# A change to a kernel

A Trainium2 kernel in raw Bass for eight cores. Each change is traced through the code before it is run; then its result is given, and at the end why.

## The inputs

From the reference program:

~~~python
kernel_name = 'mk_sandwich_d1_jaxref_1024_da26eb'
def setup_inputs(seed: int = 0):
    np.random.seed(seed)
    _w = jnp.asarray
    def _L0_attn_setup():
        import jax, jax.numpy as jnp
        import numpy as np
        import math
        EMB = 1024
        HEADS = 16
        W_STD = 0.02
        key = jax.random.key(seed)
        kx, kk, kq, kv, ku = jax.random.split(key, 5)
        b, t, e = (2, 2048, EMB)
        x = jax.random.normal(kx, (b, t, e), dtype=jnp.float32)
        Wk = jax.random.normal(kk, (e, e), dtype=jnp.float32) * W_STD
        Wq = jax.random.normal(kq, (e, e), dtype=jnp.float32) * W_STD
        lim = 1.0 / math.sqrt(e)
        Wv = jax.random.uniform(kv, (e, e), dtype=jnp.float32, minval=-lim, maxval=lim)
        Wu = jax.random.uniform(ku, (e, e), dtype=jnp.float32, minval=-lim, maxval=lim)
        bu = jnp.zeros((e,), dtype=jnp.float32)
        return {'x': x, 'Wk': Wk, 'Wq': Wq, 'Wv': Wv, 'Wu': Wu, 'bu': bu}
    _L0_attn_in = _L0_attn_setup()
    def _L0_ffn_setup():
        import jax, jax.numpy as jnp
        import numpy as np
        R = 64
        key = jax.random.key(seed)
        k1, k2, k3 = jax.random.split(key, 3)
        B, S, D_IN, D_OUT = (8, 4096, 1024, 1024)
        x = jax.random.normal(k1, (B, S, D_IN), dtype=jnp.float32)
        weight = jax.random.normal(k2, (D_OUT, D_IN), dtype=jnp.float32) * (1.0 / np.sqrt(D_IN))
        disha = jax.random.normal(k3, (R, D_OUT), dtype=jnp.float32) * 0.01
        return {'x': x, 'weight': weight, 'disha': disha}
    _L0_ffn_in = _L0_ffn_setup()
    _d = {
        "L0_attn_x": _L0_attn_in["x"],
        "L0_attn_Wk": _L0_attn_in["Wk"],
        "L0_attn_Wq": _L0_attn_in["Wq"],
        "L0_attn_Wv": _L0_attn_in["Wv"],
        "L0_attn_Wu": _L0_attn_in["Wu"],
        "L0_attn_bu": _L0_attn_in["bu"],
        "L0_ffn_weight": _L0_ffn_in["weight"],
        "L0_ffn_disha": _L0_ffn_in["disha"],
    }
    _x0 = _d["L0_attn_x"]
    _d["L0_attn_x"] = jax.random.normal(jax.random.fold_in(jax.random.key(seed), 1), (16, 2048, 1024), dtype=_x0.dtype)
    del _x0
    return _d
~~~

## The kernel

This version passes the check below. Parts that the changes do not touch are left out, as marked.

~~~python
import contextlib
import numpy as np
import ml_dtypes
import concourse.bass as bass
import concourse.mybir as mybir
from concourse.bass_utils import run_bass_kernel_spmd
F32 = mybir.dt.float32
BF16 = mybir.dt.bfloat16
AF = mybir.ActivationFunctionType
ALU = mybir.AluOpType
NB = 2
T = 2048
D = 1024
NTC = 16
NDC = 8
NFC = 8
NW = 4
NUN = NB * NW * NFC
NST = 16
NG = NUN * NST
NGL = NG - NFC * NST
NIT = NB * NTC
QR = 10
EPS = 1e-5
SCALE = 0.125
class Chain:
    def __init__(self, eng, sem):
        self.eng, self.sem, self.n = eng, sem, 0
    def tick(self, inst):
        inst.then_inc(self.sem, 1)
        self.n += 1
    def wait(self):
        self.eng.wait_ge(self.sem, self.n)
class Timetable:
    def __init__(self):
        self.order = []
        self.at = {}
        self.fill = [[] for _ in range(NG)]
        self.head = [[] for _ in range(4)]
        self.tail = []
        self.done = {}
        self.ends = [-9, -9]
        self.due = []
        for n in range(NG // 8 - 1):
            if n % 2 or 8 * n >= NGL:
                self.due.append((8 * n + 10, [("A", n)]))
        for tc in range(NTC):
            self.due.append((self.ln_step(tc) + 12, [("L", tc, 0), ("L", tc, 1)]))
        self.due.sort()
        for c in range(4):
            self.head[c] = [("K", 0, 0, c)]
            if c < 2:
                self.head[c] += [("Q", 0, c, 0)]
            self.head[c] += [("V", 0, 0, 2 * c), ("V", 0, 0, 2 * c + 1)]
            for g in self.head[c]:
                self.enter(g)
        for b in range(NB):
            for w in range(NW):
                self.window(b, w)
        n0 = NIT - 2
        self.tail = [("A", NG // 8 - 1), ("Y", n0, 0), ("Y", n0, 1), ("Y", n0 + 1, 0),
                     ("Y", n0 + 1, 1)]
        for g in self.tail:
            self.enter(g)
        self.services()
    def enter(self, g):
        self.at[g] = len(self.order)
        self.order.append(g)
    @staticmethod
    def step(s):
        if s < NGL:
            u, st = divmod(s, NST)
            return u, st // 8, st % 8
        sub, k = divmod(s - NGL, NST * NFC // 2)
        return NUN - NFC + k // 8, sub, k % 8
    @staticmethod
    def parts(g):
        if g[0] == "gap":
            return g[1]
        if g[0] == "K":
            return NDC - g[2]
        if g[0] == "Q":
            return g[3] + 1
        if g[0] == "A":
            return 2 if 8 * g[1] >= NGL else 4
        if g[0] in ("X", "L"):
            return 4
        return 16 if g[0] == "V" else 8
    @staticmethod
    def weight(g):
        return {"V": 0.5, "X": 0.28, "L": 0.28, "A": 0.28}.get(g[0], 1.0)
    def lay(self, groups, s0, s1):
        def attempt(rate):
            t, ends, due, out = float(s0), list(self.ends), list(self.due), []
            todo = list(groups)
            while todo or (due and due[0][0] < s1):
                if due and due[0][0] <= t:
                    now = due.pop(0)[1]
                elif todo:
                    now = [todo.pop(0)]
                else:
                    t = max(t, due[0][0])
                    continue
                for g in now:
                    if g[0] == "gap":
                        t += g[1]
                        continue
                    t = max(t, ends[-2] + 2)
                    n = self.parts(g)
                    took = max(n * self.weight(g) / rate, 1.0)
                    run = {}
                    for i in range(n):
                        run.setdefault(int(t + i * took / n), []).append(i)
                    out.append((g, run))
                    t += took
                    ends = [ends[-1], max(run)]
            return t, ends, due, out
        lo, hi = 0.5, 40.0
        for _ in range(30):
            mid = (lo + hi) / 2
            if attempt(mid)[0] > s1:
                lo = mid
            else:
                hi = mid
        _, self.ends, self.due, out = attempt(hi)
        for g, run in out:
            self.enter(g)
            for s, i in run.items():
                self.fill[s].append((g, i[0], i[-1] + 1))
            self.done[g] = max(run)
    @staticmethod
    def ln_step(tc):
        return NFC * NST * (1 + tc // 7) + 4 + 18 * (tc % 7)
    def window(self, b, w):
        wi = b * NW + w
        s0 = wi * NFC * NST
        y = [[("Y", (wi - 1) * 4 + t, h) for h in range(2)] for t in range(4)]
        x = [[("X", (wi - 1) * 4 + t, h) for h in range(2)] for t in range(4)]
        f = [[("F", (wi - 1) * 4 + t, h) for h in range(2)] for t in range(4)]
        if w == 0:
            late = [y[0], y[1] + x[0], f[0], y[2] + x[1], f[1], y[3] + x[2], f[2] + x[3],
                    [("gap", 2)] + f[3]]
            for fc in range(NFC):
                g = [("Q", b, 1, 0)] if b and fc == 0 else []
                if fc < 7:
                    g += [("K", b, fc + 1, q) for q in range(4)]
                    g += [("Q", b, 0, fc + 1), ("Q", b, 1, fc + 1)]
                p = fc // 2 + 1
                if p < 4:
                    g += [("V", b, p, 4 * (fc % 2) + i) for i in range(4)]
                if wi:
                    g += late[fc]
                lead = 5 if wi == 0 and fc == 0 else 0
                self.lay(g, s0 + fc * NST + lead, s0 + (fc + 1) * NST - 1)
        elif w < 3:
            q = [("Q", b, w + 1, fc) for fc in range(NFC)]
            self.due += [(s0 + 16 * fc - 15, [q[fc]]) for fc in range(2, NFC)]
            self.due.sort()
            self.lay([q[0], q[1]], s0, s0 + 14)
            gap = ("gap", 2)
            self.lay([*y[0], *y[1], gap, *x[0], gap, *f[0], *y[2], *x[1], gap, *f[1], *y[3], *x[2],
                      gap, *f[2], *x[3], gap, *f[3]], s0 + 15, s0 + 127)
        elif b + 1 < NB:
            gap = ("gap", 2)
            self.lay([], s0, s0 + 14)
            self.lay([*y[0], *y[1], *x[0], gap, *f[0], *y[2], *x[1], gap, *f[1], *y[3], *x[2], gap,
                      *f[2]], s0 + 15, s0 + 94)
            self.lay([*x[3]] + [("K", b + 1, 0, i) for i in range(4)] + [*f[3], ("Q", b + 1, 0, 0)]
                     + [("V", b + 1, 0, i) for i in range(8)], s0 + 94, s0 + 126)
        else:
            gap = ("gap", 2)
            n = NIT - 4
            self.lay([], s0, s0 + 14)
            yl, xl, fl = [[[(k, n + i, h) for h in range(2)] for i in range(2)] for k in "YXF"]
            self.lay([*y[0], *y[1], gap, *x[0], gap, *f[0], *y[2], *x[1], gap, *f[1], *y[3]],
                     s0 + 15, s0 + 73)
            self.lay([*x[2], gap, *f[2], *yl[0], *x[3], gap, *f[3], *yl[1], *xl[0], gap,
                      *fl[0], ("gap", 4), *xl[1], gap, *fl[1]], s0 + 74, s0 + 126)
    def services(self):
        self.dve = [[] for _ in range(NG + len(self.tail) + 1)]
        self.sp = [[] for _ in range(NG + len(self.tail) + 1)]
        self.pool = [[] for _ in range(NG + len(self.tail) + 1)]
        self.wq_order = [(b, w, fc) for b in range(NB) for w in (0, 2, 3) for fc in range(NFC)]
        chain = []
        cost = {"ev": 0.75, "norm": 0.65, "mk": 0.25, "mq": 0.25, "weff": 0.75, "La": 0.7, "Lb": 1.2, "Lc": 0.9,
                "Ya": 0.7, "Yb": 1.2, "Yc": 1.5, "Yd": 0.7, "Ye": 1.2, "Yf": 0.9, "Fa": 0.7, "Fb": 1.2,
                "Fc": 1.2, "Fd": 1.4}
        def put(s, it):
            self.sp[s].append(it)
        def drain(s, upto=None, most=1):
            while chain and (most > 0 or upto in chain):
                it = chain.pop(0)
                most -= cost[it[0]]
                self.dve[s].append(it)
                if it[0] in ("Lb", "Yb", "Ye", "Fb"):
                    self.pool[s].append(("rs", it[0], it[1]))
                if it[0] == "Fd":
                    put(min(s + 1, max(s, NG)), ("out", it[1]))
                    if it[1] + 2 < NIT:
                        put(min(s + 5, max(s, NG)), ("xo", it[1] + 2))
                elif it[0] == "Lc":
                    if it[1] + 1 < NTC:
                        put(s + 1, ("xl", it[1] + 1))
        def after(g, s):
            if g[0] == "V":
                self.dve[s].append(("ev", g))
                if g[3] == 7 and (g[2] + 2 < 4 or g[1] + 1 < NB):
                    nb, np_ = (g[1], g[2] + 2) if g[2] + 2 < 4 else (g[1] + 1, g[2] - 2)
                    self.pool[s].append(("wv", nb, np_))
            elif g[0] == "K":
                self.dve[s].append(("ev", g))
                if g[3] == 3:
                    nb, nf = (g[1], g[2] + 2) if g[2] + 2 < 8 else (g[1] + 1, g[2] - 6)
                    if nb < NB:
                        self.pool[s].append(("wk", nb, nf))
                        mask.append((s + 6, ("mk", nb, nf)))
            elif g[0] == "Q":
                self.dve[s].append(("ev", g))
                if g[2]:
                    i = self.wq_order.index((g[1], 0 if g[2] == 1 else g[2], g[3])) + 2
                    if i < len(self.wq_order):
                        self.pool[s].append(("wq", i))
                        mask.append((s + 6, ("mq", i)))
            elif g[0] == "Y":
                drain(s, ("Yc", g[1] - 1), 0)
                self.dve[s].append(("ev", g))
                chain.extend([("Ya", g[1])] if g[2] == 0 else
                             [(i, g[1]) for i in ("Yb", "Yc", "Yd", "Ye", "Yf")])
                if g[2] == 1:
                    if (g[1] + 2) // 4 == g[1] // 4 and g[1] + 2 < NIT - 2:
                        put(s + 1 if s < NG else s, ("ao", g[1] + 2))
            elif g[0] == "A":
                self.dve[s].append(("ev", g))
                u, sub, _ = self.step(8 * g[1])
                if not (8 * g[1] >= NGL and sub):
                    put(s + 1 if s < NG else s, ("ob", g[1]))
                if u % NFC == NFC - 1 and not (8 * g[1] >= NGL and sub):
                    n = u // NFC * 4 + (2 * sub if 8 * g[1] >= NGL else 0)
                    put(s + 3 if s < NG else s, ("ao", n))
                    put(s + 3 if s < NG else s, ("ao", n + 1))
            elif g[0] == "X":
                self.dve[s].append(("ev", g))
            elif g[0] == "L":
                self.dve[s].append(("ev", g))
                if g[2] == 1:
                    put(s + 1, ("ls", g[1]))
            else:
                drain(s, ("Fd", g[1] - 1), 0)
                self.dve[s].append(("ev", g))
                chain.extend([("Fa", g[1])] if g[2] == 0 else
                             [("Fb", g[1]), ("Fc", g[1]), ("Fd", g[1])])
        mask = [(0, ("mk", 0, 1)), (0, ("mq", 1)), (7, ("mk", 0, 2)), (7, ("mq", 2))]
        room = 0.0
        self.pool[0] = [("wk", 0, 2), ("wq", 2), ("wv", 0, 2)]
        for s in range(NG):
# ... lines 256 to 259 left out
                self.dve[s].append(("norm", s // 8))
            if 8 <= s < 72 and s % 4 == 0:
                self.pool[s].append(("wu" if s < 40 else "wf", (s - 8) // 4 % 8))
            if wi == 0 and fc == 7 and st < 8:
                chain.append(("weff", st))
            if wi == 1 and k == 0:
                self.sp[s].append(("xo", 0))
                self.sp[s].append(("xo", 1))
            if wi == 0 and k == 120:
                self.sp[s].append(("xl", 0))
            if 1 <= wi <= 3 and s in [self.ln_step(tc) for tc in range(NTC)]:
                tc = [self.ln_step(tc) for tc in range(NTC)].index(s)
                chain[:0] = [("La", tc), ("Lb", tc), ("Lc", tc)]
            if wi == 3 and k % 5 == 0 and k // 5 < NTC:
                put(s + 8, ("lt", k // 5))
            while mask and mask[0][0] <= s:
                self.dve[s].append(mask.pop(0)[1])
            for g, _, hi in self.fill[s]:
                if hi == self.parts(g):
                    after(g, s)
            room = min(room, 0.5) + (1.5 if k < 112 and wi % NW == 0 else 1.1 if s >= NGL else 1.0)
            had = len(self.dve[s])
            room -= sum(cost[it[0]] for it in self.dve[s])
            drain(s, None, room)
# ... lines 284 to 293 left out
        for items in self.pool:
# ... lines 295 to 297 left out
def build_nc():
    tt = Timetable()
    nc = bass.Bass("TRN2", target_bir_lowering=False)
    x_d = nc.dram_tensor("x", [NB, T, D], F32, kind="ExternalInput").ap()
    w_d = {k: nc.dram_tensor(k, [D, D], F32, kind="ExternalInput").ap()
           for k in ("wk", "wq", "wu", "wf")}
    w_d["wv"] = nc.dram_tensor("wv", [512, 2048], F32, kind="ExternalInput").ap()
    bu_d = nc.dram_tensor("bu", [1, D], F32, kind="ExternalInput").ap()
    disha_d = nc.dram_tensor("disha", [64, D], F32, kind="ExternalInput").ap()
    mku_d = nc.dram_tensor("mku", [128, 128], BF16, kind="ExternalInput").ap()
    mkl_d = nc.dram_tensor("mkl", [128, 128], BF16, kind="ExternalInput").ap()
    ln_d = nc.dram_tensor("ln_b", [T, D], BF16).ap()
    o_d = nc.dram_tensor("o_b", [2, D, 512], BF16).ap()
    out_d = nc.dram_tensor("out", [NB, T, D], F32, kind="ExternalOutput").ap()
    es = contextlib.ExitStack()
    def sb(name, shape, dt):
        return es.enter_context(nc.sbuf_tensor(name, shape, dt))
    def pst(name, n):
        return es.enter_context(nc.psum_tensor(name, [128, n], F32))
    def sem(name):
        return es.enter_context(nc.semaphore(name))
# ... lines 319 to 328 left out
    ob = [sb(f"ob{j}", [128, 512], BF16) for j in range(2)]
# ... lines 330 to 344 left out
    def fam(pfx):
        t = sb(pfx, [128, 2 * 18], F32)
        return [dict(st=t[:, 18 * j:18 * j + 12], mv=t[:, 18 * j + 12:18 * j + 14],
                     mean=t[:, 18 * j + 12:18 * j + 13], var=t[:, 18 * j + 13:18 * j + 14],
                     rstd=t[:, 18 * j + 14:18 * j + 15], nb=t[:, 18 * j + 15:18 * j + 16],
                     ve=t[:, 18 * j + 16:18 * j + 17], nm=t[:, 18 * j + 17:18 * j + 18])
                for j in range(2)]
# ... lines 352 to 362 left out
    m_wk, m_wq, d2_rdy, weff = sem("m_wk"), sem("m_wq"), sem("d2_rdy"), sem("weff")
    ld_x = [sem(f"ld_x{j}") for j in range(4)]
    ln1_st, ln1a, ln1b = sem("ln1_st"), sem("ln1a"), sem("ln1b")
    idn_v, tr_mm, tr_ev = sem("idn_v"), sem("tr_mm"), sem("tr_ev")
    st_ln = sem("st_ln")
    ln_ld1 = sem("ln_ld1")
    ones_v = sem("ones_v")
    s_mm, p_exp, av_mm, nrm = sem("s_mm"), sem("p_exp"), sem("av_mm"), sem("nrm")
    f_mm, f_ev = sem("f_mm"), sem("f_ev")
    st_ob = [sem(f"st_ob{j}") for j in range(2)]
# ... lines 373 to 380 left out
    def sync_program(e):
        def lnx_dst(tc):
            return lnxt[:].rearrange("p (dc t) -> p dc t", dc=NDC)[:, :, tc * 128:(tc + 1) * 128]
# ... lines 384 to 395 left out
        for s in range(NG + len(tt.tail) + 1):
            for it in tt.sp[s]:
                if it[0] == "ao":
                    n = it[1]
                    wi, t = divmod(n, 4)
                    if n == 0:
                        e.wait_ge(weff, 8)
                    if n >= 2:
                        e.wait_ge(f_mm, tt.at[("Y", n - 2, 1)] + 1)
                    done = 64 * (wi + 1) if wi < NB * NW - 1 else 64 * (wi + 1 + t // 2)
                    e.wait_ge(st_ob[0], done)
                    e.wait_ge(st_ob[1], done)
                    e.dma_start(aot[n % 2][:].rearrange("p (ec q) -> p ec q", ec=NDC),
                                o_d[wi % 2].rearrange("(ec p) q -> p ec q", p=128)
                                [:, :, t * 128:(t + 1) * 128]).then_inc(ld_ao[n % 2], 16)
                elif it[0] == "ob":
                    n = it[1]
                    k = a_order.index(n)
                    u, sub, _ = tt.step(8 * n)
                    wi, fc = divmod(u, NFC)
                    q0, nq = (2 * sub, 2) if 8 * n >= NGL else (0, 4)
                    e.wait_ge(f_ev, tt.at[("A", n)] + 1)
                    if fc == 0 and wi >= 2:
                        e.wait_ge(f_mm, tt.at[("Y", (wi - 2) * 4 + 3, 1)] + 1)
                    e.dma_start(o_d[wi % 2, fc * 128:(fc + 1) * 128, q0 * 128:(q0 + nq) * 128],
                                obt[k % 2][:, 0:nq * 128]).then_inc(st_ob[k % 2], 16)
                elif it[0] == "out":
                    n = it[1]
# ... lines 424 to 426 left out
                elif it[0] == "ls":
                    tc = it[1]
                    e.wait_ge(f_ev, tt.at[("L", tc, 1)] + 1)
                    e.dma_start(ln_d[tc * 128:(tc + 1) * 128, :], lnt[:]).then_inc(st_ln, 16)
                elif it[0] == "xo":
                    n = it[1]
                    if n < 2:
                        e.wait_ge(ln1a, NTC)
                    else:
                        e.wait_ge(st_out[n % 2], 16 * (n // 2))
                    e.dma_start(xt[n % 2][:], x_d[n // NTC, (n % NTC) * 128:(n % NTC + 1) * 128, :]
                                ).then_inc(ld_x[n % 2], 16)
                elif it[0] == "xl":
                    tc = it[1]
                    if tc == 0:
                        e.wait_ge(ln1a, NTC)
                    else:
                        e.wait_ge(ln1b, tc)
                    e.dma_start(xt[2][:], x_d[1, tc * 128:(tc + 1) * 128, :]).then_inc(ld_x[2], 16)
                else:
                    tc = it[1]
                    e.wait_ge(st_ln, 16 * (tc + 1))
                    if tc == 0:
                        e.wait_ge(f_mm, tt.at[("Q", 0, 3, 7)] + 1)
                    e.dma_start(lnx_dst(tc), ln_d[tc * 128:(tc + 1) * 128, :]
                                .rearrange("p (dc t) -> p dc t", dc=NDC)).then_inc(ln_ld1, 16)
        for j in range(2):
            e.wait_ge(st_out[j], 16 * NIT // 2)
    def pe_program(e):
        def s_step(s):
            u, sub, j = tt.step(s)
            b, w, fc = u // 32, (u // 8) % 4, u % 8
            ps = psS[s % 2]
            if u == 0 and sub == 0:
                e.wait_ge(f_ev, max(tt.at[("Q", 0, 0, 0)], tt.at[("K", 0, 0, (2 * j + 1) // 4)]) + 1)
            elif sub == 0 and j == 0:
                e.wait_ge(f_ev, max(tt.at[("Q", b, w, fc)], tt.at[("K", b, fc, 3)]) + 1)
            if s >= 2:
                e.wait_ge(p_exp, s - 1)
            q0 = (u % QR) * 512 + sub * 256
            for i in range(2):
                k0 = fc * T + (2 * j + i) * 128
                e.matmul(ps[:, i * 256:(i + 1) * 256], kfm[0:64, k0:k0 + 128],
                         qf[0:64, q0:q0 + 256], start=(i == 0), stop=True,
                         tile_position=(0, 0), skip_group_check=True)
                m = e.matmul(ps[:, 512 + i * 256:512 + (i + 1) * 256], kfm[64:128, k0:k0 + 128],
                             qf[64:128, q0:q0 + 256], start=(i == 0), stop=True,
                             tile_position=(64, 0), skip_group_check=True)
            m.then_inc(s_mm, 1)
        def av_step(s):
            u, sub, j = tt.step(s)
            b, w, fc = u // 32, (u // 8) % 4, u % 8
            n = s // 8
            ps, p = psO[n % 2], pt[s % 4]
            if s == 0:
                e.wait_ge(ones_v, 1)
            if j == 0 and n >= 2:
                e.wait_ge(nrm, n - 1)
            if u == 0 and sub == 0:
                e.wait_ge(f_ev, tt.at[("V", 0, 0, j)] + 1)
            elif sub == 0 and j == 0 and w == 0 and fc % 2 == 0:
                e.wait_ge(f_ev, tt.at[("V", b, fc // 2, 7)] + 1)
            e.wait_ge(p_exp, s + 1)
            for i in range(2):
                kc = 2 * j + i
                for h in range(2):
                    for qb in range(2):
                        v0 = (kc * 16 + fc * 2 + h) * 65
                        c0 = (h * 2 + qb) * 66
                        m = e.matmul(ps[:, c0:c0 + 65],
                                     p[:, h * 512 + i * 256 + qb * 128:
                                       h * 512 + i * 256 + (qb + 1) * 128],
                                     vp[:, v0:v0 + 65],
                                     start=(kc == 0 and h == 0 and qb == 0), stop=(kc == NTC - 1),
                                     skip_group_check=True)
            m.then_inc(av_mm, 1)
        def ln_wait(b, c):
            if b == 0:
                e.wait_ge(tr_ev, 8 * (c + 1))
            else:
                e.wait_ge(ln_ld1, 64 * (c + 1))
        def group(g, lo, hi):
            gi = tt.at[g]
            ps = psF[gi % 2]
            if lo == 0 and gi >= 2:
                e.wait_ge(f_ev, gi - 1)
            if g[0] == "K":
                _, b, fc, q = g
                if lo == 0:
                    e.wait_ge(m_wk, b * NFC + fc + 1)
                    if fc == 0:
                        ln_wait(b, q)
# ... lines 519 to 587 left out
            if hi == tt.parts(g):
                m.then_inc(f_mm, 1)
        def turn(tc):
            for h in range(2):
# ... lines 592 to 603 left out
        first = [g for c in range(4) for g in tt.head[c]]
        for tc in range(6):
            turn(tc)
        for i, g in enumerate(first):
# ... lines 608 to 610 left out
            if i in (4, 8):
                s_step(i // 2 - 2)
                s_step(i // 2 - 1)
        e.wait_ge(tr_ev, 2 * NTC)
        def paired(s):
            return s // (NFC * NST) % NW == 0
        for s in range(NG):
            if paired(s):
                if s % 2 == 0:
# ... lines 620 to 652 left out
        def normalise(tc):
            e.wait_ge(ln1_st, tc + 1)
            if tc >= 4:
                e.wait_ge(tr_mm, 2 * (tc - 3))
            f = fam1[tc % 2]
            e.activation(lnp[tc % 4][:], xt[tc % 4][:], AF.Identity, bias=f["nb"],
                         scale=f["rstd"]).then_inc(ln1a, 1)
        def turned(tc):
            for h in range(2):
                e.wait_ge(tr_mm, 2 * tc + h + 1)
                dst = lnxt[:].rearrange("p (dc t) -> p dc t", dc=NDC)
                e.activation(dst[:, 4 * h:4 * h + 4, tc * 128:(tc + 1) * 128],
                             psO[h][:, :].rearrange("p (dc t) -> p dc t", dc=4), AF.Copy
                             ).then_inc(tr_ev, 1)
        def exp(s):
            e.wait_ge(s_mm, s + 1)
            if s >= 4:
                e.wait_ge(av_mm, s - 3)
            e.activation(pt[s % 4][:, :], psS[s % 2][:, :], AF.Exp, scale=SCALE
                         ).then_inc(p_exp, 1)
# ... lines 673 to 687 left out
    def dve_program(e):
        own = Chain(e, dve_own)
        def stats(f, src):
            e.bn_stats(f["st"][:, 0:6], src[:, 0:512])
            own.tick(e.bn_stats(f["st"][:, 6:12], src[:, 512:1024]))
        def moments(f):
            own.wait()
            own.tick(e.bn_aggr(f["mv"], f["st"]))
            own.wait()
            e.tensor_scalar(f["ve"], f["var"], EPS, None, ALU.add).then_inc(v_rdy, 1)
        def evict(g):
            gi = tt.at[g]
            ps = psF[gi % 2]
            e.wait_ge(f_mm, gi + 1)
            if g[0] == "K":
                _, b, fc, q = g
                if b:
                    e.wait_ge(s_mm, ((b * NW - 1) * NFC + fc + 1) * NST)
                op = e.tensor_copy(kfm[:, fc * T + q * 512:fc * T + (q + 1) * 512], ps[:, :])
            elif g[0] == "Q":
                _, b, w, fc = g
                u = (b * NW + w) * NFC + fc
                if u >= QR:
                    e.wait_ge(s_mm, (u - QR + 1) * NST)
                op = e.tensor_copy(qf[:, (u % QR) * 512:(u % QR + 1) * 512], ps[:, :])
            elif g[0] == "V":
                _, b, p, tp = g
                if b:
                    e.wait_ge(av_mm, ((b * NW - 1) * NFC + 2 * p + 2) * NST)
                op = e.tensor_copy(
                    vp[:].rearrange("p (tc g c) -> p tc g c", tc=NTC, g=16)
                    [:, 2 * tp:2 * tp + 2, 4 * p:4 * p + 4, 0:64],
                    ps[:, :].rearrange("p (tc g c) -> p tc g c", tc=2, g=4))
            elif g[0] == "A":
# ... lines 722 to 729 left out
                else:
                    if k >= 2:
                        e.wait_ge(st_ob[k % 2], 16 * (k // 2))
                    op = e.tensor_copy(obt[k % 2][:, 0:w], ps[:, 0:w])
            elif g[0] == "X":
# ... lines 735 to 779 left out
        def mask_wk(b, fc):
            n = b * NFC + fc
            e.wait_ge(ld_wk[n % 2], 16 * (n // 2 + 1))
            e.tensor_mul(wkb[n % 2][:, 0:128], wkb[n % 2][:, 0:128], mkl[:]).then_inc(m_wk, 1)
        def mask_wq(i):
            fc = tt.wq_order[i][2]
            e.wait_ge(ld_wq[i % 2], 16 * (i // 2 + 1))
            c = wqb[i % 2][:, fc * 128:(fc + 1) * 128]
            e.tensor_mul(c, c, mku[:]).then_inc(m_wq, 1)
        def ln1_head(tc):
            f = fam1[tc % 2]
            e.wait_ge(ld_x[tc % 4], 16 * (tc // 4 + 1))
            if tc >= 2:
                e.wait_ge(ln1a, tc - 1)
            stats(f, xt[tc % 4])
            moments(f)
            e.tensor_scalar(f["nm"], f["mean"], -1.0, None, ALU.mult).then_inc(v_rdy, 1)
# ... lines 797 to 807 left out
        first = [g for c in range(4) for g in tt.head[c]]
# ... lines 809 to 933 left out
        def load_wk(b, fc):
            n = b * NFC + fc
            if n >= 2:
                pb, pf = divmod(n - 2, NFC)
                e.wait_ge(f_mm, tt.at[("K", pb, pf, 3)] + 1)
            e.dma_start(wkb[n % 2][:, 0:(NDC - fc) * 128],
                        w_d["wk"][fc * 128:(fc + 1) * 128, fc * 128:D]).then_inc(ld_wk[n % 2], 16)
        def load_wq(i):
            fc = tt.wq_order[i][2]
            if i >= 2:
                pb, pw, pf = tt.wq_order[i - 2]
                e.wait_ge(f_mm, tt.at[("Q", pb, 1 if pw == 0 else pw, pf)] + 1)
            e.dma_start(wqb[i % 2][:, 0:(fc + 1) * 128],
                        w_d["wq"][fc * 128:(fc + 1) * 128, 0:(fc + 1) * 128]
                        ).then_inc(ld_wq[i % 2], 16)
        def load_wv(b, p):
            n = b * 4 + p
            if n >= 2:
                e.wait_ge(f_mm, tt.at[("V", (n - 2) // 4, (n - 2) % 4, 7)] + 1)
            e.dma_start(wvb[n % 2][:], w_d["wv"][p * 128:(p + 1) * 128, :]
                        ).then_inc(ld_wv[n % 2], 16)
# ... lines 955 to 996 left out
_NC_CACHE = None
def kernel(L0_attn_x, L0_attn_Wk, L0_attn_Wq, L0_attn_Wv, L0_attn_Wu,
# ... lines 999 to 1013 left out
    if _NC_CACHE is None:
        _NC_CACHE = build_nc()
# ... lines 1016 to 1026 left out
~~~

## The check

Each version is built for the chip and then run in the instruction-level simulator with its race detector on. The run must end, and the outputs must be finite and agree with the reference within bounds. A version can fail by a data race, a semaphore race, a deadlock, NaN or inf, wrong values, a read of memory that it has not written, or a refusal by the build. The simulator fills memory that was never written with NaN and refuses most reads of bytes that still belong to an earlier tile.

## Change 1, to the kernel above

~~~diff
--- before.py
+++ after.py
@@ -21,6 +21,8 @@
 NGL = NG - NFC * NST
 NIT = NB * NTC
 QR = 10
+TB = 9
+PACE0, PACE1, PACE2 = 25, 34, 22
 EPS = 1e-5
 SCALE = 0.125
 class Chain:
@@ -37,16 +39,14 @@
         self.at = {}
         self.fill = [[] for _ in range(NG)]
         self.head = [[] for _ in range(4)]
-        self.tail = []
         self.done = {}
-        self.ends = [-9, -9]
-        self.due = []
-        for n in range(NG // 8 - 1):
-            if n % 2 or 8 * n >= NGL:
-                self.due.append((8 * n + 10, [("A", n)]))
-        for tc in range(NTC):
-            self.due.append((self.ln_step(tc) + 12, [("L", tc, 0), ("L", tc, 1)]))
-        self.due.sort()
+        self.units = [(0, w, fc) for fc in range(NFC) for w in range(2)]
+        first = [(w, fc) for k in range(4) for w, fc in ((0, 2 * k), (0, 2 * k + 1), (1, k))]
+        self.units += [(1, w, fc) for w, fc in first + [(1, fc) for fc in range(4, NFC)]]
+        for b in range(NB):
+            at = 16 + 32 * b
+            self.units[at:at] = [(b, w, fc) for w in (2, 3) for fc in range(NFC)]
+        self.pos = {g: u for u, g in enumerate(self.units)}
         for c in range(4):
             self.head[c] = [("K", 0, 0, c)]
             if c < 2:
@@ -54,9 +54,7 @@
             self.head[c] += [("V", 0, 0, 2 * c), ("V", 0, 0, 2 * c + 1)]
             for g in self.head[c]:
                 self.enter(g)
-        for b in range(NB):
-            for w in range(NW):
-                self.window(b, w)
+        self.schedule()
         n0 = NIT - 2
         self.tail = [("A", NG // 8 - 1), ("Y", n0, 0), ("Y", n0, 1), ("Y", n0 + 1, 0),
                      ("Y", n0 + 1, 1)]
@@ -87,101 +85,135 @@
             return 4
         return 16 if g[0] == "V" else 8
     @staticmethod
-    def weight(g):
-        return {"V": 0.5, "X": 0.28, "L": 0.28, "A": 0.28}.get(g[0], 1.0)
-    def lay(self, groups, s0, s1):
-        def attempt(rate):
-            t, ends, due, out = float(s0), list(self.ends), list(self.due), []
-            todo = list(groups)
-            while todo or (due and due[0][0] < s1):
-                if due and due[0][0] <= t:
-                    now = due.pop(0)[1]
-                elif todo:
-                    now = [todo.pop(0)]
-                else:
-                    t = max(t, due[0][0])
-                    continue
-                for g in now:
-                    if g[0] == "gap":
-                        t += g[1]
-                        continue
-                    t = max(t, ends[-2] + 2)
-                    n = self.parts(g)
-                    took = max(n * self.weight(g) / rate, 1.0)
-                    run = {}
-                    for i in range(n):
-                        run.setdefault(int(t + i * took / n), []).append(i)
-                    out.append((g, run))
-                    t += took
-                    ends = [ends[-1], max(run)]
-            return t, ends, due, out
-        lo, hi = 0.5, 40.0
-        for _ in range(30):
-            mid = (lo + hi) / 2
-            if attempt(mid)[0] > s1:
-                lo = mid
-            else:
-                hi = mid
-        _, self.ends, self.due, out = attempt(hi)
-        for g, run in out:
-            self.enter(g)
-            for s, i in run.items():
-                self.fill[s].append((g, i[0], i[-1] + 1))
-            self.done[g] = max(run)
+    def cost(g):
+        return {"V": 0.12, "X": 0.06, "L": 0.06, "A": 0.06}.get(g[0], 0.216)
     @staticmethod
     def ln_step(tc):
-        return NFC * NST * (1 + tc // 7) + 4 + 18 * (tc % 7)
-    def window(self, b, w):
-        wi = b * NW + w
-        s0 = wi * NFC * NST
-        y = [[("Y", (wi - 1) * 4 + t, h) for h in range(2)] for t in range(4)]
-        x = [[("X", (wi - 1) * 4 + t, h) for h in range(2)] for t in range(4)]
-        f = [[("F", (wi - 1) * 4 + t, h) for h in range(2)] for t in range(4)]
-        if w == 0:
-            late = [y[0], y[1] + x[0], f[0], y[2] + x[1], f[1], y[3] + x[2], f[2] + x[3],
-                    [("gap", 2)] + f[3]]
+        return 24 + 14 * tc
+    @staticmethod
+    def turn_step(tc):
+        return NUN // 2 * NST - 124 + 4 * tc
+    def lists(self):
+        q = [(0, w, fc) for fc in range(1, NFC) for w in range(2)]
+        q += [(0, w, fc) for w in (2, 3) for fc in range(NFC)]
+        q += [(1, w, fc) for fc in range(NFC) for w in range(2)]
+        q += [(1, w, fc) for w in (2, 3) for fc in range(NFC)]
+        want = {"Q": [], "K": [], "V": [], "Y": [], "A": [], "X": [], "F": [], "L": []}
+        for b, w, fc in q:
+            u = self.pos[(b, w, fc)]
+            late = NST * u - 12
+            if b == 0 and w == 3:
+                late = min(late, NST * (self.pos[(0, 3, 0)] - 1) + 2 * fc)
+            want["Q"].append((late, ("Q", b, w, fc)))
+        for i in range(len(want["Q"]) - 2, -1, -1):
+            late, g = want["Q"][i]
+            want["Q"][i] = (min(late, want["Q"][i + 1][0] - 6), g)
+        for b in range(NB):
             for fc in range(NFC):
-                g = [("Q", b, 1, 0)] if b and fc == 0 else []
-                if fc < 7:
-                    g += [("K", b, fc + 1, q) for q in range(4)]
-                    g += [("Q", b, 0, fc + 1), ("Q", b, 1, fc + 1)]
-                p = fc // 2 + 1
-                if p < 4:
-                    g += [("V", b, p, 4 * (fc % 2) + i) for i in range(4)]
-                if wi:
-                    g += late[fc]
-                lead = 5 if wi == 0 and fc == 0 else 0
-                self.lay(g, s0 + fc * NST + lead, s0 + (fc + 1) * NST - 1)
-        elif w < 3:
-            q = [("Q", b, w + 1, fc) for fc in range(NFC)]
-            self.due += [(s0 + 16 * fc - 15, [q[fc]]) for fc in range(2, NFC)]
-            self.due.sort()
-            self.lay([q[0], q[1]], s0, s0 + 14)
-            gap = ("gap", 2)
-            self.lay([*y[0], *y[1], gap, *x[0], gap, *f[0], *y[2], *x[1], gap, *f[1], *y[3], *x[2],
-                      gap, *f[2], *x[3], gap, *f[3]], s0 + 15, s0 + 127)
-        elif b + 1 < NB:
-            gap = ("gap", 2)
-            self.lay([], s0, s0 + 14)
-            self.lay([*y[0], *y[1], *x[0], gap, *f[0], *y[2], *x[1], gap, *f[1], *y[3], *x[2], gap,
-                      *f[2]], s0 + 15, s0 + 94)
-            self.lay([*x[3]] + [("K", b + 1, 0, i) for i in range(4)] + [*f[3], ("Q", b + 1, 0, 0)]
-                     + [("V", b + 1, 0, i) for i in range(8)], s0 + 94, s0 + 126)
-        else:
-            gap = ("gap", 2)
-            n = NIT - 4
-            self.lay([], s0, s0 + 14)
-            yl, xl, fl = [[[(k, n + i, h) for h in range(2)] for i in range(2)] for k in "YXF"]
-            self.lay([*y[0], *y[1], gap, *x[0], gap, *f[0], *y[2], *x[1], gap, *f[1], *y[3]],
-                     s0 + 15, s0 + 73)
-            self.lay([*x[2], gap, *f[2], *yl[0], *x[3], gap, *f[3], *yl[1], *xl[0], gap,
-                      *fl[0], ("gap", 4), *xl[1], gap, *fl[1]], s0 + 74, s0 + 126)
+                if b or fc:
+                    want["K"] += [(NST * self.pos[(b, 0, fc)] - 12, ("K", b, fc, i))
+                                  for i in range(4)]
+            for p in range(4):
+                if b or p:
+                    want["V"] += [(NST * self.pos[(b, 0, 2 * p)] - 22 + i, ("V", b, p, i))
+                                  for i in range(8)]
+        for n in range(NIT - 2):
+            late = (NUN // 4 * NST + 24 + PACE0 * n if n < TB else
+                    NUN // 2 * NST + 10 + PACE1 * (n - TB) if n < NTC else
+                    NUN // 2 * NST + 202 + PACE2 * (n - NTC))
+            for k in "YXF":
+                want[k] += [(late, (k, n, h)) for h in range(2)]
+        for n in range(NG // 8 - 1):
+            if n % 2 or 8 * n >= NGL:
+                want["A"].append((8 * n, ("A", n)))
+        for tc in range(NTC):
+            want["L"] += [(self.ln_step(tc) + 20, ("L", tc, h)) for h in range(2)]
+        return want
+    def ready(self, g):
+        end = self.done.get
+        k = g[0]
+        if k == "K":
+            _, b, fc, i = g
+            t = end(("K", b, fc - 2, 3), -9) + 8 if fc > 1 else end(("K", b - 1, fc + 6, 3), -9) + 8
+            if b:
+                t = max(t, NST * (self.pos[(0, 3, fc)] + 1) + 1, self.turn_step(4 * i + 3) + 8)
+            return t
+        if k == "V":
+            _, b, p, i = g
+            t = end(("V", b, p - 2, 7), -9) + 10 if p > 1 else end(("V", b - 1, p + 2, 7), -9) + 10
+            if b:
+                t = max(t, NST * (self.pos[(0, 3, 2 * p + 1)] + 1) + 3,
+                        self.turn_step(2 * i + 1) + 8)
+            return t
+        if k == "Q":
+            _, b, w, fc = g
+            t = NST * (self.pos[(b, w, fc)] - QR + 1) + 2
+            i = self.wq_order.index((b, 0 if w == 1 else w, fc))
+            if i > 1:
+                pb, pw, pf = self.wq_order[i - 2]
+                t = max(t, end(("Q", pb, 1 if pw == 0 else pw, pf), -9) + 8)
+            if b and w < 2 and fc == 0:
+                t = max(t, self.turn_step(4 * w + 3) + 8)
+            return t
+        if k == "A":
+            return 8 * g[1] + 10
+        if k == "L":
+            return self.ln_step(g[1]) + 10
+        _, n, h = g
+        if h:
+            return end((k, n, 0))
+        if k == "Y":
+            b, w = n // NTC, n // 4 % 4
+            if n >= NIT - 4:
+                t = NGL + NFC * NST // 2 + 16
+            else:
+                t = NST * (self.pos[(b, w, NFC - 1)] + 1) + 14
+            if n:
+                t = max(t, end(("Y", n - 1, 1), 9999) + 6)
+            if n > 1:
+                t = max(t, end(("F", n - 2, 1), 9999) + 9, end(("Y", n - 2, 1)) + 7)
+            return t
+        if k == "X":
+            return end(("Y", n, 1), 9999) + 11
+        return max(end(("X", n, 1), 9999) + 3, end(("F", n - 1, 1), 9999 if n else -9) + 6)
+    @staticmethod
+    def budget(s):
+        return (0.6 if s < 64 else 0.5 if s < NUN // 4 * NST else 0.56 if s < NUN // 2 * NST else
+                0.72 if s < NUN // 2 * NST + 192 else 0.48 if s < NGL else 0.7)
+    def schedule(self):
+        self.wq_order = [(b, w, fc) for b in range(NB) for w in (0, 2, 3) for fc in range(NFC)]
+        want = self.lists()
+        now, left, spare, bank = None, 0.0, 0.0, [-9, -9]
+        part = 0
+        for s in range(3, NG):
+            left = min(left, 0.0) + self.budget(s)
+            if s % 2:
+                left += min(spare, 0.3)
+            while left > 0:
+                if now is None:
+                    some = [v[0] for v in want.values() if v and self.ready(v[0][1]) <= s]
+                    if not some or 2 * (bank[-2] // 2 + 1) > s:
+                        break
+                    now, part = min(some)[1], 0
+                    want[now[0]].pop(0)
+                    self.enter(now)
+                    self.fill[s].append((now, 0, 0))
+                elif not self.fill[s] or self.fill[s][-1][0] != now:
+                    self.fill[s].append((now, part, part))
+                part += 1
+                left -= self.cost(now)
+                self.fill[s][-1] = (now, self.fill[s][-1][1], part)
+                if part == self.parts(now):
+                    bank = [bank[-1], s]
+                    self.done[now] = s
+                    now = None
+            spare = max(left, 0.0)
+        assert now is None and not any(want.values()), (now, want)
     def services(self):
         self.dve = [[] for _ in range(NG + len(self.tail) + 1)]
         self.sp = [[] for _ in range(NG + len(self.tail) + 1)]
         self.pool = [[] for _ in range(NG + len(self.tail) + 1)]
-        self.wq_order = [(b, w, fc) for b in range(NB) for w in (0, 2, 3) for fc in range(NFC)]
-        chain = []
+        chain, stored = [], set()
         cost = {"ev": 0.75, "norm": 0.65, "mk": 0.25, "mq": 0.25, "weff": 0.75, "La": 0.7, "Lb": 1.2, "Lc": 0.9,
                 "Ya": 0.7, "Yb": 1.2, "Yc": 1.5, "Yd": 0.7, "Ye": 1.2, "Yf": 0.9, "Fa": 0.7, "Fb": 1.2,
                 "Fc": 1.2, "Fd": 1.4}
@@ -227,17 +259,21 @@
                 chain.extend([("Ya", g[1])] if g[2] == 0 else
                              [(i, g[1]) for i in ("Yb", "Yc", "Yd", "Ye", "Yf")])
                 if g[2] == 1:
-                    if (g[1] + 2) // 4 == g[1] // 4 and g[1] + 2 < NIT - 2:
+                    stored.add(("Y", g[1]))
+                    if ("ob", g[1] + 2) in stored:
                         put(s + 1 if s < NG else s, ("ao", g[1] + 2))
             elif g[0] == "A":
                 self.dve[s].append(("ev", g))
                 u, sub, _ = self.step(8 * g[1])
                 if not (8 * g[1] >= NGL and sub):
                     put(s + 1 if s < NG else s, ("ob", g[1]))
-                if u % NFC == NFC - 1 and not (8 * g[1] >= NGL and sub):
-                    n = u // NFC * 4 + (2 * sub if 8 * g[1] >= NGL else 0)
-                    put(s + 3 if s < NG else s, ("ao", n))
-                    put(s + 3 if s < NG else s, ("ao", n + 1))
+                b, w, fc = self.units[u]
+                if fc == NFC - 1 and not (8 * g[1] >= NGL and sub):
+                    n = (b * NW + w) * 4
+                    for i in range(2 if 8 * g[1] >= NGL else 4):
+                        stored.add(("ob", n + i))
+                        if n + i < 2 or ("Y", n + i - 2) in stored:
+                            put(s + 3 if s < NG else s, ("ao", n + i))
             elif g[0] == "X":
                 self.dve[s].append(("ev", g))
             elif g[0] == "L":
@@ -260,24 +296,26 @@
                 self.dve[s].append(("norm", s // 8))
             if 8 <= s < 72 and s % 4 == 0:
                 self.pool[s].append(("wu" if s < 40 else "wf", (s - 8) // 4 % 8))
-            if wi == 0 and fc == 7 and st < 8:
-                chain.append(("weff", st))
-            if wi == 1 and k == 0:
+            if 112 <= s < 120:
+                chain.append(("weff", s - 112))
+            if s == NUN // 4 * NST - 24:
                 self.sp[s].append(("xo", 0))
                 self.sp[s].append(("xo", 1))
-            if wi == 0 and k == 120:
+            if s == 6:
                 self.sp[s].append(("xl", 0))
-            if 1 <= wi <= 3 and s in [self.ln_step(tc) for tc in range(NTC)]:
+            if s in [self.ln_step(tc) for tc in range(NTC)]:
                 tc = [self.ln_step(tc) for tc in range(NTC)].index(s)
                 chain[:0] = [("La", tc), ("Lb", tc), ("Lc", tc)]
-            if wi == 3 and k % 5 == 0 and k // 5 < NTC:
-                put(s + 8, ("lt", k // 5))
+            if s in [self.turn_step(tc) for tc in range(NTC)]:
+                put(s, ("lt", [self.turn_step(tc) for tc in range(NTC)].index(s)))
             while mask and mask[0][0] <= s:
                 self.dve[s].append(mask.pop(0)[1])
-            for g, _, hi in self.fill[s]:
+            for g, lo, hi in self.fill[s]:
+                if g[0] == "X" and g[2] == 0 and lo == 0:
+                    drain(s, ("Yf", g[1]), 0)
                 if hi == self.parts(g):
                     after(g, s)
-            room = min(room, 0.5) + (1.5 if k < 112 and wi % NW == 0 else 1.1 if s >= NGL else 1.0)
+            room = min(room, 0.5) + 1.05
             had = len(self.dve[s])
             room -= sum(cost[it[0]] for it in self.dve[s])
             drain(s, None, room)
@@ -307,7 +345,7 @@
     mku_d = nc.dram_tensor("mku", [128, 128], BF16, kind="ExternalInput").ap()
     mkl_d = nc.dram_tensor("mkl", [128, 128], BF16, kind="ExternalInput").ap()
     ln_d = nc.dram_tensor("ln_b", [T, D], BF16).ap()
-    o_d = nc.dram_tensor("o_b", [2, D, 512], BF16).ap()
+    o_d = nc.dram_tensor("o_b", [NB * NW, D, 512], BF16).ap()
     out_d = nc.dram_tensor("out", [NB, T, D], F32, kind="ExternalOutput").ap()
     es = contextlib.ExitStack()
     def sb(name, shape, dt):
@@ -365,7 +403,7 @@
     ln1_st, ln1a, ln1b = sem("ln1_st"), sem("ln1a"), sem("ln1b")
     idn_v, tr_mm, tr_ev = sem("idn_v"), sem("tr_mm"), sem("tr_ev")
     st_ln = sem("st_ln")
-    ln_ld1 = sem("ln_ld1")
+    ln_ld1 = [sem(f"ln_ld1_{j}") for j in range(4)]
     ones_v = sem("ones_v")
     s_mm, p_exp, av_mm, nrm = sem("s_mm"), sem("p_exp"), sem("av_mm"), sem("nrm")
     f_mm, f_ev = sem("f_mm"), sem("f_ev")
@@ -402,22 +440,23 @@
                         e.wait_ge(weff, 8)
                     if n >= 2:
                         e.wait_ge(f_mm, tt.at[("Y", n - 2, 1)] + 1)
-                    done = 64 * (wi + 1) if wi < NB * NW - 1 else 64 * (wi + 1 + t // 2)
-                    e.wait_ge(st_ob[0], done)
-                    e.wait_ge(st_ob[1], done)
+                    k = tt.pos[(wi // NW, wi % NW, NFC - 1)]
+                    if n >= NIT - 4:
+                        k = NUN - 1
+                    e.wait_ge(st_ob[0], 16 * (k // 2 + 1))
+                    e.wait_ge(st_ob[1], 16 * ((k + 1) // 2))
                     e.dma_start(aot[n % 2][:].rearrange("p (ec q) -> p ec q", ec=NDC),
-                                o_d[wi % 2].rearrange("(ec p) q -> p ec q", p=128)
+                                o_d[wi].rearrange("(ec p) q -> p ec q", p=128)
                                 [:, :, t * 128:(t + 1) * 128]).then_inc(ld_ao[n % 2], 16)
                 elif it[0] == "ob":
                     n = it[1]
                     k = a_order.index(n)
                     u, sub, _ = tt.step(8 * n)
-                    wi, fc = divmod(u, NFC)
+                    b, w, fc = tt.units[u]
+                    wi = b * NW + w
                     q0, nq = (2 * sub, 2) if 8 * n >= NGL else (0, 4)
                     e.wait_ge(f_ev, tt.at[("A", n)] + 1)
-                    if fc == 0 and wi >= 2:
-                        e.wait_ge(f_mm, tt.at[("Y", (wi - 2) * 4 + 3, 1)] + 1)
-                    e.dma_start(o_d[wi % 2, fc * 128:(fc + 1) * 128, q0 * 128:(q0 + nq) * 128],
+                    e.dma_start(o_d[wi, fc * 128:(fc + 1) * 128, q0 * 128:(q0 + nq) * 128],
                                 obt[k % 2][:, 0:nq * 128]).then_inc(st_ob[k % 2], 16)
                 elif it[0] == "out":
                     n = it[1]
@@ -449,13 +488,13 @@
                     if tc == 0:
                         e.wait_ge(f_mm, tt.at[("Q", 0, 3, 7)] + 1)
                     e.dma_start(lnx_dst(tc), ln_d[tc * 128:(tc + 1) * 128, :]
-                                .rearrange("p (dc t) -> p dc t", dc=NDC)).then_inc(ln_ld1, 16)
+                                .rearrange("p (dc t) -> p dc t", dc=NDC)).then_inc(ln_ld1[tc // 4], 16)
         for j in range(2):
             e.wait_ge(st_out[j], 16 * NIT // 2)
     def pe_program(e):
         def s_step(s):
             u, sub, j = tt.step(s)
-            b, w, fc = u // 32, (u // 8) % 4, u % 8
+            b, w, fc = tt.units[u]
             ps = psS[s % 2]
             if u == 0 and sub == 0:
                 e.wait_ge(f_ev, max(tt.at[("Q", 0, 0, 0)], tt.at[("K", 0, 0, (2 * j + 1) // 4)]) + 1)
@@ -475,7 +514,7 @@
             m.then_inc(s_mm, 1)
         def av_step(s):
             u, sub, j = tt.step(s)
-            b, w, fc = u // 32, (u // 8) % 4, u % 8
+            b, w, fc = tt.units[u]
             n = s // 8
             ps, p = psO[n % 2], pt[s % 4]
             if s == 0:
@@ -504,7 +543,7 @@
             if b == 0:
                 e.wait_ge(tr_ev, 8 * (c + 1))
             else:
-                e.wait_ge(ln_ld1, 64 * (c + 1))
+                e.wait_ge(ln_ld1[c], 64)
         def group(g, lo, hi):
             gi = tt.at[g]
             ps = psF[gi % 2]
@@ -613,7 +652,7 @@
                 s_step(i // 2 - 1)
         e.wait_ge(tr_ev, 2 * NTC)
         def paired(s):
-            return s // (NFC * NST) % NW == 0
+            return True
         for s in range(NG):
             if paired(s):
                 if s % 2 == 0:
@@ -706,7 +745,7 @@
                 op = e.tensor_copy(kfm[:, fc * T + q * 512:fc * T + (q + 1) * 512], ps[:, :])
             elif g[0] == "Q":
                 _, b, w, fc = g
-                u = (b * NW + w) * NFC + fc
+                u = tt.pos[(b, w, fc)]
                 if u >= QR:
                     e.wait_ge(s_mm, (u - QR + 1) * NST)
                 op = e.tensor_copy(qf[:, (u % QR) * 512:(u % QR + 1) * 512], ps[:, :])
~~~

### Trace

1. The hunks in order.
   - Constants TB and PACE0..2 are new.
   - `__init__` builds `units` and `pos`, and `schedule()` replaces the window loop.
   - `weight`, `lay` and `window` go. `cost`, `lists`, `ready`, `budget` and `schedule` come, and they fill `fill`, `at` and `done`.
   - `services`: `ao` is issued through the set `stored`; xo, xl, L and lt steps move; X forces a drain up to Yf.
   - `o_d` grows to 8 windows of DRAM, and the wait on Y before an `ob` store goes.
   - `ln_ld1` becomes four semaphores.
   - SP `ao`/`ob` waits on `st_ob` are recomputed from `pos`.
   - PE: `s_step` and `av_step` read `tt.units[u]`, and `paired` is always True.
   - DVE: the Q eviction uses `tt.pos`.

2. Unit order by hand. Batch 0 starts as (0,0,0),(0,1,0),(0,0,1)..., 16 units. Inserting at 16 puts (0,2,fc) at 16..23 and (0,3,fc) at 24..31. Batch 1 starts at 32: (1,0,0),(1,0,1),(1,1,0),(1,0,2),(1,0,3),(1,1,1)... up to (1,1,7)=47. The insertion at 48 gives (1,2,fc) at 48..55 and (1,3,fc) at 56..63. That is 64 units, and the last eight are still one window, as `step` needs above NGL=896.

3. K and V evictions keep their old constants. Are they stale? For b=1, K waits `s_mm >= (24+fc+1)*16`. The last reader of kfm chunk fc is (0,3,fc) at position 24+fc, so the count is exact. V waits `av_mm >= (24+2p+2)*16`, and its last reader is (0,3,2p+1) at 24+2p+1. Exact as well.

4. First-use waits in PE. `s_step` waits for Q(b,w,fc) and K(b,fc,3) at the start of each unit after unit 0. `av_step` waits for V only where w==0 and fc is even. In batch 1, (1,0,2) at 35 precedes (1,1,1) at 37, and (1,1,k) always follows (1,0,2k+1), so the w=0 unit carries the wait before any w=1 reader. The same holds for batch 0. Q(0,1,0), unit 1, is in `head[1]`.

5. The qf ring of ten. Writer u waits `s_mm >= (u-9)*16`, which is the end of unit u-10. The largest u is 63, so the highest waited unit is 53, below 56, where s is still linear in u. Could DVE block on a Q evicted too early? The Q list runs (1,0,fc),(1,1,fc), and positions go 32,34,33,37,35,40,36,43,38. Q(1,1,3) at 43 is ready at 546 by `NST * (pos - QR + 1) + 2`, while Q(1,0,4) at 38 is due at 596. Q(1,1,7) at 47 is ready at 610, and nothing behind it is due before then. No cycle.

6. wq buffers. `wq_order` is set at the top of `schedule`, before `ready` and `services` use it. A load of i waits f_mm of the w=1/2/3 Q of i-2, the mask follows at s+6, and `ready` keeps Q at least 8 steps later. The order of Qs with w>0 equals `wq_order`, so `m_wq` counts stay aligned.

7. `ob`/`ao` counts. One stored A exists per unit below 56, and eight more with sub 0 above NGL, so a_order index k equals the unit index and ends at 63. For k=14 (window 0) the waits are st_ob[0]>=128 and st_ob[1]>=112: even stores 0..14 are 8, odd stores 1..13 are 7. Correct. For k=63 both are 512, as before. Can a later store fill the count? An eviction into obt[k%2] waits `st_ob[k % 2]` for 16*(k//2), so one store per semaphore is in flight. The Trainium skill's DMA page asks for one semaphore per in-flight slot, which this keeps.

8. Dropped wait on Y before `ob`. `o_d[wi]` is now a distinct slab for each of 8 windows, written once per element, so there is no write-after-read left. `ao(n)` is put when the second of "window stored" and "Y(n-2) done" happens. That is once per n, for 0..29, because only two are marked for the last window. The f_mm wait still guards aot.

9. Can Y be placed before its A? A has key 8n, Y a later one: window 0 has 232 against 280; unit 42 has 680 against 714; unit 55 has 888 against 890; the last window has 952 against 978. A also becomes ready earlier each time (unit 55: 898 against 910). A always precedes its Y.

10. lnxt reload. `lt(0)` at step 388 waits f_mm of Q(0,3,7). K and V of batch 0 are keyed far earlier (V(0,3) near 170-177), so that Q is the last reader. Could SP sit there while PE waits for an `ao` behind it? Q(0,3,7) is keyed 382 and ready from 354. Y(4), keyed 380, may go first, but its `ao` goes out after Y(2), at least six steps ahead. Work from 256 to 388 is about 55 (five blocks of 7.4, Qs 15.6, As 2) against a budget of 74, so Q(0,3,7) should land near 382. It closes by that margin.

11. ln_ld1. Each c has four loads of 16 on its own semaphore, and `ln_wait` asks 64, the full count. The old single count with loads in flight could be met by other increments; the split removes that.

12. Who orders V(1,0,2)? V(1,0,2) is keyed 492 and ready at 419, so it can precede K(1,0,1), which is ready at 424 and keyed 500. The old layout had all four Ks first. V must therefore carry its own `ln_wait(b, ...)`. The printed K branch calls it for fc==0; the V and Q branches are among the lines left out in `group`. It is unproven here. Q(1,0,0), keyed 500, ties with K(1,0,0) and loses, and Q(1,1,0), keyed 510, follows K(1,0,1), so those are covered by PE order in any case.

13. Earlier L work. `xl(0)` at step 6 waits `ln1a >= 16`, so xt[2] is free of prologue readers, and subsequent ones wait `ln1b`. L is ready 10 steps after La, Lb and Lc (cost 2.8) enter the chain's front; room grows 1.05 a step and evictions take about 0.3 to 0.5 of it, so Lc is emitted before L. The last L falls near 250, well before `lt`. xo at 232 still waits ln1a.

14. Does DVE deadlock on X? The new drain emits up to Yf in the step where X starts, before X's eviction is appended. Yc and Fd are drained as before.

15. End of the table and the assertion. Y(28) is ready at 976, F(28) ends near 1000, Y(29) runs near 990 and F(29) ends near 1011, before 1024. A(126) is ready at 1018 and short. Work after 512 is roughly 295 against 320 of budget, part of it done earlier. The assert should hold.

16. `paired` True for the last window. The body is among the left-out lines 620 to 652, so its guard at s=1022 cannot be read. A surplus `s_step(1024)` would index `units[56]` and wait p_exp 1023, which is reachable. No printed line fails there.

17. Weighing. Positions, ring slots, store counts and buffer reuse all come out exact. The riskiest new access is V(1,0,2) reading lnxt ahead of K(1,0,1); the per-quarter semaphore with `e.wait_ge(ln_ld1[c], 64)` closes it where V calls `ln_wait`, which is unseen. After that comes the `lt(0)` wait with its margin of a few steps. No printed line shows a failure, so a pass is forecast, with a data race or a deadlock as the alternatives.

Verdict before the run: it passes the check (chance of passing: 66 in 100).

### Result

The version passed the check. It also gave the right result on a Trainium2 chip.

## Why change 1 passed

A near version failed with a semaphore race:

~~~text
SemaphoreRace: PE (I-8001) waits for semaphore $126 ln_ld1 >= 64, which can be met by SP (I-26470) (incremented it to 32), SP (I-26472) (incremented it to 48), SP (I-26474) (incremented it to 64) and also by SP (I-26470) (incremented it to 32), SP (I-26472) (incremented it to 48), SP (I-26474) (incremented it to 64), SP (I-26488) (incremented it to 112): on hardware the wait may pass after either.
~~~

From that version to this one:

~~~diff
--- before.py
+++ after.py
@@ -311,5 +311,7 @@
             while mask and mask[0][0] <= s:
                 self.dve[s].append(mask.pop(0)[1])
-            for g, _, hi in self.fill[s]:
+            for g, lo, hi in self.fill[s]:
+                if g[0] == "X" and g[2] == 0 and lo == 0:
+                    drain(s, ("Yf", g[1]), 0)
                 if hi == self.parts(g):
                     after(g, s)
@@ -402,5 +404,5 @@
     idn_v, tr_mm, tr_ev = sem("idn_v"), sem("tr_mm"), sem("tr_ev")
     st_ln = sem("st_ln")
-    ln_ld1 = sem("ln_ld1")
+    ln_ld1 = [sem(f"ln_ld1_{j}") for j in range(4)]
     ones_v = sem("ones_v")
     s_mm, p_exp, av_mm, nrm = sem("s_mm"), sem("p_exp"), sem("av_mm"), sem("nrm")
@@ -487,5 +489,5 @@
                         e.wait_ge(f_mm, tt.at[("Q", 0, 3, 7)] + 1)
                     e.dma_start(lnx_dst(tc), ln_d[tc * 128:(tc + 1) * 128, :]
-                                .rearrange("p (dc t) -> p dc t", dc=NDC)).then_inc(ln_ld1, 16)
+                                .rearrange("p (dc t) -> p dc t", dc=NDC)).then_inc(ln_ld1[tc // 4], 16)
         for j in range(2):
             e.wait_ge(st_out[j], 16 * NIT // 2)
@@ -542,5 +544,5 @@
                 e.wait_ge(tr_ev, 8 * (c + 1))
             else:
-                e.wait_ge(ln_ld1, 64 * (c + 1))
+                e.wait_ge(ln_ld1[c], 64)
         def group(g, lo, hi):
             gi = tt.at[g]
~~~

The near version broke at the reload of `lnxt` for batch 1. SP issues sixteen `lt` DMAs; each adds 16 in all, complete only when it has landed. In the near version all sixteen added to one `ln_ld1`, and the PE waited for `64 * (c + 1)`. Its message shows the first such wait, `ln_ld1 >= 64`: one set of increments has SP I-26470, I-26472 and I-26474 taking the count to 32, 48 and 64; the other adds SP I-26488, which took it to 112. So a load of a later quarter could help make up 64 while a load of quarter 0 was still under way.

The DMA page states the rule: the increments of two DMAs in flight on one semaphore can fill each other's count, and completion is not in issue order.

This version sends `.then_inc(ln_ld1[tc // 4], 16)` and waits `e.wait_ge(ln_ld1[c], 64)`. Each semaphore gets exactly four increments of 16, so 64 can be met only when all four loads of that quarter have landed.

The other reuse holds too: kfm, vp and qf waits agree with the positions in `units`, and no element of `o_d` is written twice. The drain up to Yf before X also differs between the versions; the message does not bear on it.

The trace in hindsight. The forecast was right. Step 11 decided it and named the mechanism the near version's message shows.

Step 14 is true: the printed drain runs up to Yf before X's eviction is appended, and `drain(s, ("Yc", g[1] - 1), 0)` and the Fd call are unchanged. One line of step 1 is false: it speaks of "SP `ao`/`ob` waits on `st_ob`", but only the `ao` branch waits on `st_ob`; the `ob` branch only increments it. Nothing later in the trace rests on that slip.

Step 12 rested on the left-out V branch of `group`, step 16 on the left-out loop, step 7 on the unseen `a_order`; steps 10, 13 and 15 estimate the schedule. The pass settles these doubts for the simulator, and the right result on the chip is reported separately.

To carry over. When a schedule change lets a consumer start on part of a set of DMA loads, check that the wait counts in full every load that consumer needs, and that every other increment able to reach the waited semaphore is also counted in full, or is ordered after the wait or after the increments that the wait counts; a partial count on a semaphore shared with later loads that are ordered after neither proves nothing.
